# A change to a kernel

A Trainium2 kernel in Tile. Each change is traced through the code before it is run; then its result is given, and at the end why.

## The inputs

From the reference program:

~~~python
kernel_name = 'mk_adaln_ffn_d1_seqx_r2_2e9d1d'
~~~

The reference program's inputs, by name, type and shape:

~~~text
x: float32 [8, 512, 2048]
itok_B_0_23: int32 [8]
L0_cond_W: float32 [2048, 2048]
L0_cond_b: float32 [2048]
L0_cond_lora_As: float32 [32, 2048, 16]
L0_cond_lora_Bs: float32 [32, 16, 2048]
L0_ffn_route_w: float32 [8, 2048]
L0_ffn_A: float32 [8, 16, 2048]
L0_ffn_Bw: float32 [8, 2048, 16]
~~~

## The kernel

This version passes the check below.

~~~python
from contextlib import ExitStack
import concourse.bass as bass
import concourse.tile as tile
from concourse import mybir
from concourse.bass import ds, ts
from concourse.masks import make_identity
from concourse._compat import with_exitstack
F32 = mybir.dt.float32
I32 = mybir.dt.int32
ALU = mybir.AluOpType
AX = mybir.AxisListType
COND_SCALING = 2.0
@with_exitstack
def kernel_body(
    ctx: ExitStack,
    tc: tile.TileContext,
    x: bass.AP,
    itok: bass.AP,
    w: bass.AP,
    bias: bass.AP,
    cond_a: bass.AP,
    cond_b: bass.AP,
    proj: bass.AP,
    ffn_b: bass.AP,
    out: bass.AP,
):
    nc = tc.nc
    P = 128
    Q = 32
    NQ = P // Q
    B, T, D = x.shape
    DO = w.shape[0]
    NP = proj.shape[1]
    ER = ffn_b.shape[0]
    E = NP - ER
    R = ER // E
    NJ = D // P
    NO = DO // P
    DQ = D // NQ
    U = 256
    UPB = T // U
    NU = B * UPB
    TPU = U // P
    NG = U // Q
    GJ = 4
    PH = P // 2
    HB = B // 2
    assert B * R == P and ER == P
    const = ctx.enter_context(tc.tile_pool(name="const", bufs=1))
    cpool = ctx.enter_context(tc.tile_pool(name="cpool", bufs=6))
    rpool = ctx.enter_context(tc.tile_pool(name="rpool", bufs=4))
    xpool = ctx.enter_context(tc.tile_pool(name="xpool", bufs=5))
    dpool = ctx.enter_context(tc.tile_pool(name="dpool", bufs=2))
    small = ctx.enter_context(tc.tile_pool(name="small", bufs=2))
    ps_s = ctx.enter_context(tc.tile_pool(name="ps_s", bufs=2, space=bass.MemoryType.PSUM))
    def chunked(copy, dst, src):
        copy(
            dst.rearrange("p j (i a) -> p j i a", a=Q),
            src.rearrange("p (i j a) -> p j i a", i=NQ, a=Q),
        )
    ctx.enter_context(tc.manual_schedule())
    it_i = const.tile([P, B], I32, name="it_i")
    nc.gpsimd.dma_start(out=it_i, in_=itok.to_broadcast([P, B]))
    pj = cpool.tile([P, NO, NP], F32, tag="c", name="pj")
    proj_v = proj.rearrange("(c p) e -> p c e", p=P)
    bias_sb = const.tile([P, NO], F32, name="bias_sb")
    fb = const.tile([P, NJ, P], F32, name="fb")
    w_tiles = []
    def load_w(oc):
        wt = rpool.tile([P, D], F32, tag="r", name=f"w_{oc}")
        nc.sync.dma_start(out=wt, in_=w[ts(oc, P), :])
        w_tiles.append(wt)
    units = [UPB * (b + h * HB) + k for b in range(HB) for h in range(2) for k in range(UPB)]
    x_tiles = {}
    def rows_of(dram, u):
        b, k = divmod(u, UPB)
        return dram[b, ts(k, U), :].rearrange("(g t) (i d) -> i t g d", t=Q, i=NQ)
    def load_x(u):
        xt = xpool.tile([P, NG, DQ], F32, tag="x", name=f"x_{u}")
        src = rows_of(x, u)
        for i, eng in ((0, nc.sync), (2, nc.scalar), (1, nc.sync), (3, nc.scalar)):
            eng.dma_start(out=xt[ts(i, Q)], in_=src[i])
        x_tiles[u] = xt
    nc.scalar.dma_start(out=pj[:, :2], in_=proj_v[:, :2])
    load_w(0)
    nc.scalar.dma_start(out=pj[:, 2:], in_=proj_v[:, 2:])
    nc.scalar.dma_start(out=bias_sb, in_=bias)
    for oc in range(1, 4):
        load_w(oc)
    ident = const.tile([P, P], F32, name="ident")
    make_identity(nc, ident)
    own_i = const.tile([P, B], I32, name="own_i")
    nc.gpsimd.iota(own_i, pattern=[[-R, B]], base=0, channel_multiplier=1)
    own = const.tile([P, B], F32, name="own")
    nc.vector.tensor_copy(own, own_i)
    ge0 = const.tile([P, B], F32, name="ge0")
    nc.vector.tensor_scalar(ge0, own, 0.0, None, ALU.is_ge)
    mask = const.tile([P, B], F32, name="mask")
    nc.vector.tensor_scalar(mask, own, float(R - 1), None, ALU.is_le)
    nc.vector.tensor_tensor(mask, mask, ge0, ALU.mult)
    rank_i = const.tile([P, E], I32, name="rank_i")
    nc.gpsimd.iota(rank_i, pattern=[[-1, E]], base=E, channel_multiplier=0)
    rank = const.tile([P, E], F32, name="rank")
    nc.vector.tensor_copy(rank, rank_i)
    it_f = const.tile([P, B], F32, name="it_f")
    nc.vector.tensor_scalar(it_f, it_i, float(R), None, ALU.mult)
    nc.vector.tensor_tensor(it_f, it_f, own, ALU.add)
    nc.vector.tensor_tensor(it_f, it_f, mask, ALU.mult)
    row_f = const.tile([P, 1], F32, name="row_f")
    nc.vector.tensor_reduce(row_f, it_f, AX.X, ALU.add)
    row_i = const.tile([P, 1], I32, name="row_i")
    nc.vector.tensor_copy(row_i, row_f)
    raw = [xpool.tile([P, 2, D], F32, tag="x", name=f"raw_{k}") for k in range(2)]
    ad_b = raw[0][:, 0, :]
    nc.gpsimd.indirect_dma_start(
        out=ad_b,
        out_offset=None,
        in_=cond_b,
        in_offset=bass.IndirectOffsetOnAxis(ap=row_i, axis=0),
    )
    ad_ar = raw[0][:, 1, :]
    nc.gpsimd.indirect_dma_start(
        out=ad_ar,
        out_offset=None,
        in_=cond_a,
        in_offset=bass.IndirectOffsetOnAxis(ap=row_i, axis=0),
    )
    ad_a = const.tile([P, NJ, P], F32, name="ad_a")
    chunked(nc.gpsimd.tensor_copy, ad_a, ad_ar)
    c_sb = cpool.tile([P, NJ, NP], F32, tag="c", name="c_sb")
    GRP = 512 // NP
    groups = [(j0, min(GRP, NJ - j0)) for j0 in range(0, NJ, GRP)]
    c0b = const.tile([P, NP], F32, name="c0b")
    gm = const.tile([P, B, NP], F32, name="gm")
    with tc.tile_pool(name="ps_c", bufs=len(groups), space=bass.MemoryType.PSUM) as ps_c:
        pcs = [
            ps_c.tile([P, GRP, NP], F32, tag="pc", name=f"pc_{j0}") for j0, n in groups
        ]
        def fold_w(oc):
            wv = dpool.tile([P, NJ, P], F32, tag="d", name=f"wv_{oc}")
            chunked(nc.scalar.copy, wv, w_tiles[oc])
            for pc, (j0, n) in zip(pcs, groups):
                for k in range(n):
                    nc.tensor.matmul(
                        pc[:, k, :],
                        wv[:, j0 + k, :],
                        pj[:, oc, :],
                        start=(oc == 0 and k == 0),
                        stop=(oc == NO - 1),
                        skip_group_check=True,
                    )
                if oc == NO - 1:
                    nc.scalar.copy(c_sb[:, j0 : j0 + n, :], pc[:, :n, :])
        def fold_bias():
            pb = ps_s.tile([1, NP], F32, tag="s", name="pb")
            for oc in range(NO):
                nc.tensor.matmul(
                    pb,
                    bias_sb[:, oc : oc + 1],
                    pj[:, oc, :],
                    start=(oc == 0),
                    stop=(oc == NO - 1),
                )
            c0 = const.tile([1, NP], F32, name="c0")
            nc.vector.tensor_copy(c0, pb)
            nc.gpsimd.partition_broadcast(c0b, c0)
        ad_bT = raw[1][:, 1, :].rearrange("p (c q) -> p c q", q=P)
        def turn_adapters(g):
            pt = ps_s.tile([P, 4, P], F32, tag="s", name=f"pbT_{g}")
            for k in range(4):
                nc.tensor.transpose(pt[:, k, :], ad_b[:, ts(4 * g + k, P)], ident)
            nc.scalar.copy(ad_bT[:, 4 * g : 4 * g + 4, :], pt)
        def project_adapters():
            pg = ps_s.tile([P, NP], F32, tag="s", name="pg")
            for oc in range(NO):
                nc.tensor.matmul(
                    pg,
                    ad_bT[:, oc, :],
                    pj[:, oc, :],
                    start=(oc == 0),
                    stop=(oc == NO - 1),
                )
            g_sb = const.tile([P, NP], F32, name="g_sb")
            nc.vector.tensor_copy(g_sb, pg)
            for b in range(B):
                nc.vector.tensor_scalar(
                    gm[:, b, :], g_sb, mask[:, b : b + 1], COND_SCALING, ALU.mult, ALU.mult
                )
        for oc in range(NO):
            fold_w(oc)
            if oc + 4 < NO:
                load_w(oc + 4)
            if oc == 2:
                fbr = raw[1][:, 0, :]
                nc.scalar.dma_start(out=fbr, in_=ffn_b)
                chunked(nc.gpsimd.tensor_copy, fb, fbr)
            if oc in (3, 6, 9):
                load_x(units[oc // 3 - 1])
            if oc == 7:
                fold_bias()
            if oc in (8, 9, 10, 11):
                turn_adapters(oc - 8)
            if oc == 12:
                project_adapters()
                load_x(units[3])
    ps_m = ctx.enter_context(tc.tile_pool(name="ps_m", bufs=2, space=bass.MemoryType.PSUM))
    ps_d = ctx.enter_context(tc.tile_pool(name="ps_d", bufs=2, space=bass.MemoryType.PSUM))
    m_tiles = {}
    def fold_adapters(b):
        pair = (b, b + HB)
        for bb in pair:
            m_tiles[bb] = cpool.tile([P, NJ, NP], F32, tag="c", name=f"m_{bb}")
        for j0, n in groups:
            pms = [
                ps_m.tile([P, GRP, NP], F32, tag="m", name=f"pm_{bb}_{j0}") for bb in pair
            ]
            for k in range(n):
                for h, bb in enumerate(pair):
                    nc.tensor.matmul(
                        pms[h][:, k, :],
                        ad_a[ts(h, PH), j0 + k, :],
                        gm[ts(h, PH), bb, :],
                        start=True,
                        stop=True,
                    )
            for h, bb in enumerate(pair):
                nc.vector.tensor_tensor(
                    m_tiles[bb][:, j0 : j0 + n, :],
                    c_sb[:, j0 : j0 + n, :],
                    pms[h][:, :n, :],
                    ALU.add,
                )
    xT_tiles = {}
    wh_tiles = {}
    whT_tiles = {}
    def turn_x(u, t):
        xT = rpool.tile([P, NJ, P], F32, tag="r", name=f"xT_{u}_{t}")
        nc.vector.transpose(
            xT.rearrange("p j (g t) -> p g j t", t=Q),
            x_tiles[u][:, ts(t, NQ), :].rearrange("p g (j a) -> p g j a", a=Q),
        )
        xT_tiles[u, t] = xT
    def heads(u, t):
        xT = xT_tiles.pop((u, t))
        m = m_tiles[u // UPB]
        ph = ps_s.tile([P, NP], F32, tag="s", name=f"ph_{u}_{t}")
        for j in range(NJ):
            nc.tensor.matmul(
                ph, xT[:, j, :], m[:, j, :], start=(j == 0), stop=(j == NJ - 1)
            )
        n = f"{u}_{t}"
        hl = small.tile([P, NP], F32, tag="hl", name=f"hl_{n}")
        nc.vector.tensor_tensor(hl, ph, c0b, ALU.add)
        top = small.tile([P, 1], F32, tag="top", name=f"top_{n}")
        nc.vector.tensor_reduce(top, hl[:, ER:NP], AX.X, ALU.max)
        key = small.tile([P, E], F32, tag="key", name=f"key_{n}")
        nc.vector.tensor_scalar(key, hl[:, ER:NP], top, None, ALU.is_equal)
        nc.vector.tensor_tensor(key, key, rank, ALU.mult)
        win = small.tile([P, 1], F32, tag="win", name=f"win_{n}")
        nc.vector.tensor_reduce(win, key, AX.X, ALU.max)
        rw = small.tile([P, E], F32, tag="rw", name=f"rw_{n}")
        nc.vector.tensor_scalar(rw, rank, win, top, ALU.is_equal, ALU.mult)
        wh = small.tile([P, ER], F32, tag="wh", name=f"wh_{n}")
        nc.vector.tensor_tensor(
            wh.rearrange("p (e r) -> p e r", r=R),
            hl[:, :ER].rearrange("p (e r) -> p e r", r=R),
            rw.unsqueeze(2).to_broadcast([P, E, R]),
            ALU.mult,
        )
        wh_tiles[u, t] = wh
    def turn_heads(u):
        pw = ps_s.tile([P, TPU, P], F32, tag="s", name=f"pw_{u}")
        for t in range(TPU):
            nc.tensor.transpose(pw[:, t, :], wh_tiles.pop((u, t)), ident)
        whT = small.tile([P, U], F32, tag="whT", name=f"whT_{u}")
        nc.scalar.copy(whT.rearrange("p (t q) -> p t q", q=P), pw)
        whT_tiles[u] = whT
    def delta(u, j0):
        pd = ps_d.tile([P, GJ, U], F32, tag="d", name=f"pd_{u}_{j0}")
        for k in range(GJ):
            nc.tensor.matmul(pd[:, k, :], fb[:, j0 + k, :], whT_tiles[u], start=True, stop=True)
        dl = dpool.tile([P, NG, GJ * Q], F32, tag="d", name=f"dl_{u}_{j0}")
        nc.vector.transpose(
            dl.rearrange("p g (k a) -> p k g a", a=Q),
            pd.rearrange("p k (g t) -> p k g t", t=Q),
        )
        xs = x_tiles[u][:, :, ds(j0 * Q, GJ * Q)]
        nc.gpsimd.tensor_tensor(xs, xs, dl, ALU.add)
    def store(u):
        xt = x_tiles.pop(u)
        dst = rows_of(out, u)
        for i, eng in ((0, nc.sync), (2, nc.gpsimd), (1, nc.sync), (3, nc.gpsimd)):
            eng.dma_start(out=dst[i], in_=xt[ts(i, Q)])
    fold_adapters(0)
    for t in range(TPU):
        turn_x(units[0], t)
    for n in range(NU + 1):
        u = units[n] if n < NU else None
        v = units[n - 1] if n else None
        w_ = units[n + 1] if n + 1 < NU else None
        if u is not None:
            heads(u, 0)
        if v is not None:
            delta(v, 0)
            delta(v, GJ)
        if w_ is not None:
            turn_x(w_, 0)
        if u is not None:
            heads(u, 1)
        if v is not None:
            delta(v, 2 * GJ)
            delta(v, 3 * GJ)
            store(v)
            if n + 3 < NU:
                load_x(units[n + 3])
        if w_ is not None:
            turn_x(w_, 1)
        if u is not None:
            turn_heads(u)
            if n % (2 * UPB) == 2 * UPB - 2 and n // (2 * UPB) + 1 < HB:
                fold_adapters(n // (2 * UPB) + 1)
def kernel(
    x,
    itok_B_0_23,
    L0_cond_W,
    L0_cond_b,
    L0_cond_lora_As,
    L0_cond_lora_Bs,
    L0_ffn_route_w,
    L0_ffn_A,
    L0_ffn_Bw,
):
    import numpy as np
    import concourse.bacc as bacc
    from concourse.bass_utils import run_bass_kernel_spmd
    slots, d, r = L0_cond_lora_As.shape
    e, do, _ = L0_ffn_Bw.shape
    laid = {
        "x": np.asarray(x),
        "itok": np.asarray(itok_B_0_23).reshape(1, -1),
        "w": np.asarray(L0_cond_W),
        "bias": np.asarray(L0_cond_b).reshape(-1, 128).T,
        "cond_a": np.asarray(L0_cond_lora_As).transpose(0, 2, 1).reshape(slots * r, d),
        "cond_b": np.asarray(L0_cond_lora_Bs).reshape(slots * r, -1),
        "proj": np.concatenate(
            [np.asarray(L0_ffn_A).reshape(e * r, -1), np.asarray(L0_ffn_route_w)]
        ).T,
        "ffn_b": np.asarray(L0_ffn_Bw).transpose(0, 2, 1).reshape(e * r, do),
    }
    nc = bacc.Bacc("TRN2", target_bir_lowering=False, num_devices=1)
    arrays, args = {}, []
    for name, a in laid.items():
        a = np.ascontiguousarray(a)
        arrays[f"in_{name}_dram"] = a
        args.append(
            nc.dram_tensor(
                f"in_{name}_dram", a.shape, mybir.dt.from_np(a.dtype), kind="ExternalInput"
            ).ap()
        )
    args.append(nc.dram_tensor("out_0_dram", x.shape, F32, kind="ExternalOutput").ap())
    with tile.TileContext(nc) as tc:
        kernel_body(tc, *args)
    res = run_bass_kernel_spmd(nc, [arrays], core_ids=[0])
    return res.results[0]["out_0_dram"]
~~~

## The check

Each version is built for the chip and then run in the instruction-level simulator with its race detector on. The run must end, and the outputs must be finite and agree with the reference within bounds. A version can fail by a data race, a semaphore race, a deadlock, NaN or inf, wrong values, a read of memory that it has not written, or a refusal by the build. The simulator fills memory that was never written with NaN and refuses most reads of bytes that still belong to an earlier tile. Tile gives a tile its slot at its first write; tiles of one tag take their slots in the order in which the code first writes them, while other ready work may be reordered; a deadlock over slots is found when the kernel is built.

## Change 1, to the kernel above

~~~diff
--- before.py
+++ after.py
@@ -41,56 +41,63 @@
     UPB = T // U
     NU = B * UPB
     TPU = U // P
+    NT = NU * TPU
     NG = U // Q
+    HJ = NJ // 2
     GJ = 4
-    PH = P // 2
-    HB = B // 2
-    assert B * R == P and ER == P
+    NA = NP + R
+    assert B * R == P and ER == P and DO == D and B == 2 * NQ
     const = ctx.enter_context(tc.tile_pool(name="const", bufs=1))
-    cpool = ctx.enter_context(tc.tile_pool(name="cpool", bufs=6))
     rpool = ctx.enter_context(tc.tile_pool(name="rpool", bufs=4))
     xpool = ctx.enter_context(tc.tile_pool(name="xpool", bufs=5))
-    dpool = ctx.enter_context(tc.tile_pool(name="dpool", bufs=2))
+    dpool = ctx.enter_context(tc.tile_pool(name="dpool", bufs=3))
     small = ctx.enter_context(tc.tile_pool(name="small", bufs=2))
     ps_s = ctx.enter_context(tc.tile_pool(name="ps_s", bufs=2, space=bass.MemoryType.PSUM))
-    def chunked(copy, dst, src):
-        copy(
-            dst.rearrange("p j (i a) -> p j i a", a=Q),
-            src.rearrange("p (i j a) -> p j i a", i=NQ, a=Q),
-        )
     ctx.enter_context(tc.manual_schedule())
     it_i = const.tile([P, B], I32, name="it_i")
     nc.gpsimd.dma_start(out=it_i, in_=itok.to_broadcast([P, B]))
-    pj = cpool.tile([P, NO, NP], F32, tag="c", name="pj")
-    proj_v = proj.rearrange("(c p) e -> p c e", p=P)
-    bias_sb = const.tile([P, NO], F32, name="bias_sb")
-    fb = const.tile([P, NJ, P], F32, name="fb")
+    pj = const.tile([P, NO, NP], F32, name="pj")
+    proj_v = proj.rearrange("(i j a) e -> j i a e", i=NQ, a=Q)
+    w_v = w.rearrange("(i j a) d -> j i a d", i=NQ, a=Q)
+    def load_pj(j):
+        nc.sync.dma_start(out=pj[:, j, :], in_=proj_v[j])
     w_tiles = []
-    def load_w(oc):
-        wt = rpool.tile([P, D], F32, tag="r", name=f"w_{oc}")
-        nc.sync.dma_start(out=wt, in_=w[ts(oc, P), :])
+    def load_w(j):
+        wt = rpool.tile([P, D], F32, tag="r", name=f"w_{j}")
+        nc.sync.dma_start(out=wt, in_=w_v[j])
         w_tiles.append(wt)
-    units = [UPB * (b + h * HB) + k for b in range(HB) for h in range(2) for k in range(UPB)]
+    load_pj(0)
+    load_w(0)
+    load_pj(1)
+    load_w(1)
+    for j in (2, 3):
+        load_pj(j)
+    load_w(2)
+    for j in (4, 5):
+        load_pj(j)
+    load_w(3)
     x_tiles = {}
     def rows_of(dram, u):
         b, k = divmod(u, UPB)
-        return dram[b, ts(k, U), :].rearrange("(g t) (i d) -> i t g d", t=Q, i=NQ)
+        return dram[b, ts(k, U), :].rearrange("(g t) (i d) -> g i t d", t=Q, i=NQ)
     def load_x(u):
         xt = xpool.tile([P, NG, DQ], F32, tag="x", name=f"x_{u}")
         src = rows_of(x, u)
-        for i, eng in ((0, nc.sync), (2, nc.scalar), (1, nc.sync), (3, nc.scalar)):
-            eng.dma_start(out=xt[ts(i, Q)], in_=src[i])
+        for g in range(NG):
+            nc.sync.dma_start(out=xt[:, g, :], in_=src[g])
         x_tiles[u] = xt
-    nc.scalar.dma_start(out=pj[:, :2], in_=proj_v[:, :2])
-    load_w(0)
-    nc.scalar.dma_start(out=pj[:, 2:], in_=proj_v[:, 2:])
-    nc.scalar.dma_start(out=bias_sb, in_=bias)
-    for oc in range(1, 4):
-        load_w(oc)
     ident = const.tile([P, P], F32, name="ident")
     make_identity(nc, ident)
+    warm = const.tile([P, 1], F32, name="warm")
+    nc.scalar.copy(warm, ident[:, :1])
     own_i = const.tile([P, B], I32, name="own_i")
     nc.gpsimd.iota(own_i, pattern=[[-R, B]], base=0, channel_multiplier=1)
+    quad_i = const.tile([P, NQ, 2], I32, name="quad_i")
+    nc.gpsimd.iota(
+        quad_i, pattern=[[1 - 2 * R * NQ, NQ], [-R * NQ, 2]], base=0, channel_multiplier=NQ
+    )
+    rank_i = const.tile([P, E], I32, name="rank_i")
+    nc.gpsimd.iota(rank_i, pattern=[[-1, E]], base=E, channel_multiplier=0)
     own = const.tile([P, B], F32, name="own")
     nc.vector.tensor_copy(own, own_i)
     ge0 = const.tile([P, B], F32, name="ge0")
@@ -98,48 +105,84 @@
     mask = const.tile([P, B], F32, name="mask")
     nc.vector.tensor_scalar(mask, own, float(R - 1), None, ALU.is_le)
     nc.vector.tensor_tensor(mask, mask, ge0, ALU.mult)
-    rank_i = const.tile([P, E], I32, name="rank_i")
-    nc.gpsimd.iota(rank_i, pattern=[[-1, E]], base=E, channel_multiplier=0)
     rank = const.tile([P, E], F32, name="rank")
     nc.vector.tensor_copy(rank, rank_i)
-    it_f = const.tile([P, B], F32, name="it_f")
-    nc.vector.tensor_scalar(it_f, it_i, float(R), None, ALU.mult)
-    nc.vector.tensor_tensor(it_f, it_f, own, ALU.add)
-    nc.vector.tensor_tensor(it_f, it_f, mask, ALU.mult)
-    row_f = const.tile([P, 1], F32, name="row_f")
-    nc.vector.tensor_reduce(row_f, it_f, AX.X, ALU.add)
-    row_i = const.tile([P, 1], I32, name="row_i")
+    quad = const.tile([P, B], F32, name="quad")
+    nc.vector.tensor_copy(quad, quad_i.rearrange("p i h -> p (i h)"))
+    nc.vector.tensor_tensor(quad, quad, mask, ALU.mult)
+    base = const.tile([P, 1], F32, name="base")
+    nc.vector.tensor_reduce(base, quad, AX.X, ALU.add)
+    odd = const.tile([P, 1], F32, name="odd")
+    nc.vector.tensor_reduce(
+        odd, mask.rearrange("p (i h) -> p h i", h=2)[:, 1, :], AX.X, ALU.add
+    )
+    it_f = const.tile([P, NQ, 2], F32, name="it_f")
+    nc.vector.tensor_scalar(
+        it_f, it_i.rearrange("p (k h) -> p k h", h=2), float(R * NQ), None, ALU.mult
+    )
+    row_f = const.tile([P, NQ], F32, name="row_f")
+    nc.vector.tensor_tensor(row_f, it_f[:, :, 1], it_f[:, :, 0], ALU.subtract)
+    nc.vector.tensor_scalar(row_f, row_f, odd, base, ALU.mult, ALU.add)
+    nc.vector.tensor_tensor(row_f, row_f, it_f[:, :, 0], ALU.add)
+    row_i = const.tile([P, NQ], I32, name="row_i")
     nc.vector.tensor_copy(row_i, row_f)
     raw = [xpool.tile([P, 2, D], F32, tag="x", name=f"raw_{k}") for k in range(2)]
-    ad_b = raw[0][:, 0, :]
-    nc.gpsimd.indirect_dma_start(
-        out=ad_b,
-        out_offset=None,
-        in_=cond_b,
-        in_offset=bass.IndirectOffsetOnAxis(ap=row_i, axis=0),
-    )
-    ad_ar = raw[0][:, 1, :]
-    nc.gpsimd.indirect_dma_start(
-        out=ad_ar,
-        out_offset=None,
-        in_=cond_a,
-        in_offset=bass.IndirectOffsetOnAxis(ap=row_i, axis=0),
-    )
-    ad_a = const.tile([P, NJ, P], F32, name="ad_a")
-    chunked(nc.gpsimd.tensor_copy, ad_a, ad_ar)
-    c_sb = cpool.tile([P, NJ, NP], F32, tag="c", name="c_sb")
+    def gather(k, table):
+        v = raw[0][:, k, :].rearrange("p (k d) -> p k d", k=NQ)
+        for m in range(NQ):
+            nc.gpsimd.indirect_dma_start(
+                out=v[:, m, :],
+                out_offset=None,
+                in_=table.rearrange("s (i d) -> (s i) d", i=NQ),
+                in_offset=bass.IndirectOffsetOnAxis(ap=row_i[:, m : m + 1], axis=0),
+            )
+        return v
+    ad_br = gather(0, cond_b)
+    ad_ar = gather(1, cond_a)
+    bias_o = const.tile([P, NO], F32, name="bias_o")
+    nc.gpsimd.dma_start(out=bias_o, in_=bias)
+    fbr = raw[1][:, 0, :]
+    nc.gpsimd.dma_start(out=fbr, in_=ffn_b)
+    s16 = const.tile([P, R], F32, name="s16")
+    nc.vector.tensor_reduce(s16, ident.rearrange("p (b r) -> p r b", r=R), AX.X, ALU.add)
+    sel = const.tile([P, NQ, Q], F32, name="sel")
+    nc.vector.memset(sel, 0.0)
+    nc.vector.tensor_copy(sel[:, :, :R], s16.unsqueeze(1).to_broadcast([P, NQ, R]))
+    one = const.tile([P, NQ, Q], F32, name="one")
+    nc.vector.memset(one, 0.0)
+    nc.vector.memset(one[:, :, R : R + 1], 1.0)
+    hls = []
+    for k in range(2):
+        h = const.tile([P, Q], F32, name=f"hls_{k}")
+        nc.vector.memset(h, 0.0)
+        nc.vector.memset(h[:, R : R + 1], 1.0)
+        hls.append(h)
+    cm = const.tile([P, NJ, NA + R], F32, name="cm")
+    ad_aT = const.tile([P, NJ, P], F32, name="ad_aT")
+    ad_bT = raw[1][:, 1, :].rearrange("p (j q) -> p j q", q=P)
+    fb = const.tile([P, NJ, P], F32, name="fb")
+    g4 = const.tile([P, B, NP], F32, name="g4")
     GRP = 512 // NP
     groups = [(j0, min(GRP, NJ - j0)) for j0 in range(0, NJ, GRP)]
-    c0b = const.tile([P, NP], F32, name="c0b")
-    gm = const.tile([P, B, NP], F32, name="gm")
+    def turn(dst, src, h):
+        nc.vector.transpose(
+            dst[:, ts(h, HJ), :].rearrange("p j (g t) -> p g j t", t=Q),
+            src.rearrange("p g (j a) -> p g j a", a=Q)[:, :, ts(h, HJ), :],
+        )
+    def chunked(copy, dst, src, h):
+        copy(
+            dst[:, ts(h, HJ), :].rearrange("p j (i a) -> p j i a", a=Q),
+            src.rearrange("p (i j a) -> p j i a", i=NQ, a=Q)[:, ts(h, HJ)],
+        )
     with tc.tile_pool(name="ps_c", bufs=len(groups), space=bass.MemoryType.PSUM) as ps_c:
         pcs = [
             ps_c.tile([P, GRP, NP], F32, tag="pc", name=f"pc_{j0}") for j0, n in groups
         ]
         def fold_w(oc):
             wv = dpool.tile([P, NJ, P], F32, tag="d", name=f"wv_{oc}")
-            chunked(nc.scalar.copy, wv, w_tiles[oc])
-            for pc, (j0, n) in zip(pcs, groups):
+            chunked(nc.scalar.copy, wv, w_tiles[oc], 0)
+            chunked(nc.vector.tensor_copy, wv, w_tiles[oc], 1)
+            for q, (pc, (j0, n)) in enumerate(zip(pcs, groups)):
                 for k in range(n):
                     nc.tensor.matmul(
                         pc[:, k, :],
@@ -150,175 +193,213 @@
                         skip_group_check=True,
                     )
                 if oc == NO - 1:
-                    nc.scalar.copy(c_sb[:, j0 : j0 + n, :], pc[:, :n, :])
-        def fold_bias():
-            pb = ps_s.tile([1, NP], F32, tag="s", name="pb")
-            for oc in range(NO):
-                nc.tensor.matmul(
-                    pb,
-                    bias_sb[:, oc : oc + 1],
-                    pj[:, oc, :],
-                    start=(oc == 0),
-                    stop=(oc == NO - 1),
-                )
-            c0 = const.tile([1, NP], F32, name="c0")
-            nc.vector.tensor_copy(c0, pb)
-            nc.gpsimd.partition_broadcast(c0b, c0)
-        ad_bT = raw[1][:, 1, :].rearrange("p (c q) -> p c q", q=P)
-        def turn_adapters(g):
-            pt = ps_s.tile([P, 4, P], F32, tag="s", name=f"pbT_{g}")
-            for k in range(4):
-                nc.tensor.transpose(pt[:, k, :], ad_b[:, ts(4 * g + k, P)], ident)
-            nc.scalar.copy(ad_bT[:, 4 * g : 4 * g + 4, :], pt)
+                    copy = nc.scalar.copy if q % 2 == 0 else nc.vector.tensor_copy
+                    copy(cm[:, j0 : j0 + n, R:NA], pc[:, :n, :])
+        bias_q = const.tile([P, NJ], F32, name="bias_q")
+        bp = const.tile([P, NP], F32, name="bp")
+        def turn_bias():
+            for i in range(NQ):
+                for k in range(NQ):
+                    nc.gpsimd.tensor_copy(
+                        bias_q[ts(i, Q)].rearrange("p (h k) -> p k h", k=NQ)[:, k, :],
+                        bias_o[ts(k, Q), ts(i, NQ)],
+                    )
+        def fold_bias(js):
+            for j in js:
+                if j == 0:
+                    nc.vector.tensor_scalar(bp, pj[:, 0, :], bias_q[:, :1], None, ALU.mult)
+                else:
+                    nc.vector.scalar_tensor_tensor(
+                        bp, pj[:, j, :], bias_q[:, j : j + 1], bp, ALU.mult, ALU.add
+                    )
+        gm = const.tile([P, B, NP], F32, name="gm")
+        c0q = const.tile([P, NP], F32, name="c0q")
         def project_adapters():
             pg = ps_s.tile([P, NP], F32, tag="s", name="pg")
-            for oc in range(NO):
+            for j in range(NO):
                 nc.tensor.matmul(
-                    pg,
-                    ad_bT[:, oc, :],
-                    pj[:, oc, :],
-                    start=(oc == 0),
-                    stop=(oc == NO - 1),
+                    pg, ad_bT[:, j, :], pj[:, j, :], start=(j == 0), stop=(j == NO - 1)
                 )
-            g_sb = const.tile([P, NP], F32, name="g_sb")
-            nc.vector.tensor_copy(g_sb, pg)
             for b in range(B):
                 nc.vector.tensor_scalar(
-                    gm[:, b, :], g_sb, mask[:, b : b + 1], COND_SCALING, ALU.mult, ALU.mult
+                    gm[:, b, :], pg, mask[:, b : b + 1], COND_SCALING, ALU.mult, ALU.mult
                 )
+            pb = ps_s.tile([P, NP], F32, tag="s", name="pb")
+            nc.tensor.matmul(
+                pb, one.rearrange("p i s -> p (i s)"), bp, start=True, stop=True
+            )
+            nc.scalar.copy(c0q, pb)
+        def spread_adapters(b0):
+            n = min(GRP, B - b0)
+            pq = ps_s.tile([P, GRP, NP], F32, tag="s", name=f"pq_{b0}")
+            nc.tensor.matmul(
+                pq[:, :n, :],
+                sel.rearrange("p i s -> p (i s)"),
+                gm[:, b0 : b0 + n, :],
+                start=True,
+                stop=True,
+            )
+            nc.vector.tensor_tensor(
+                g4[:, b0 : b0 + n, :],
+                pq[:, :n, :],
+                c0q.unsqueeze(1).to_broadcast([P, n, NP]),
+                ALU.add,
+            )
         for oc in range(NO):
             fold_w(oc)
             if oc + 4 < NO:
+                if oc + 6 < NO:
+                    load_pj(oc + 6)
                 load_w(oc + 4)
             if oc == 2:
-                fbr = raw[1][:, 0, :]
-                nc.scalar.dma_start(out=fbr, in_=ffn_b)
-                chunked(nc.gpsimd.tensor_copy, fb, fbr)
-            if oc in (3, 6, 9):
-                load_x(units[oc // 3 - 1])
-            if oc == 7:
-                fold_bias()
-            if oc in (8, 9, 10, 11):
-                turn_adapters(oc - 8)
+                turn_bias()
+            if oc in (4, 5):
+                chunked(nc.gpsimd.tensor_copy, fb, fbr, oc - 4)
+            if oc in (5, 6):
+                turn(ad_bT, ad_br, oc - 5)
+            if oc in (7, 8):
+                turn(ad_aT, ad_ar, oc - 7)
+            if oc in (9, 10):
+                fold_bias(range(8 * (oc - 9), 8 * (oc - 8)))
+            if oc in (7, 9, 11):
+                load_x((oc - 7) // 2)
             if oc == 12:
                 project_adapters()
-                load_x(units[3])
-    ps_m = ctx.enter_context(tc.tile_pool(name="ps_m", bufs=2, space=bass.MemoryType.PSUM))
+            if oc in (13, 14, 15):
+                spread_adapters(GRP * (oc - 13))
+            if oc == 13:
+                for b in range(2):
+                    nc.scalar.copy(
+                        cm[:, :, ds(b * NA, R)], ad_aT[:, :, ts(b, R)]
+                    )
+    ps_h = ctx.enter_context(tc.tile_pool(name="ps_h", bufs=2, space=bass.MemoryType.PSUM))
     ps_d = ctx.enter_context(tc.tile_pool(name="ps_d", bufs=2, space=bass.MemoryType.PSUM))
-    m_tiles = {}
-    def fold_adapters(b):
-        pair = (b, b + HB)
-        for bb in pair:
-            m_tiles[bb] = cpool.tile([P, NJ, NP], F32, tag="c", name=f"m_{bb}")
-        for j0, n in groups:
-            pms = [
-                ps_m.tile([P, GRP, NP], F32, tag="m", name=f"pm_{bb}_{j0}") for bb in pair
-            ]
-            for k in range(n):
-                for h, bb in enumerate(pair):
-                    nc.tensor.matmul(
-                        pms[h][:, k, :],
-                        ad_a[ts(h, PH), j0 + k, :],
-                        gm[ts(h, PH), bb, :],
-                        start=True,
-                        stop=True,
-                    )
-            for h, bb in enumerate(pair):
-                nc.vector.tensor_tensor(
-                    m_tiles[bb][:, j0 : j0 + n, :],
-                    c_sb[:, j0 : j0 + n, :],
-                    pms[h][:, :n, :],
-                    ALU.add,
-                )
     xT_tiles = {}
+    ph_tiles = {}
+    hT_tiles = {}
     wh_tiles = {}
+    pw_tiles = {}
     whT_tiles = {}
-    def turn_x(u, t):
-        xT = rpool.tile([P, NJ, P], F32, tag="r", name=f"xT_{u}_{t}")
-        nc.vector.transpose(
-            xT.rearrange("p j (g t) -> p g j t", t=Q),
-            x_tiles[u][:, ts(t, NQ), :].rearrange("p g (j a) -> p g j a", a=Q),
-        )
-        xT_tiles[u, t] = xT
-    def heads(u, t):
-        xT = xT_tiles.pop((u, t))
-        m = m_tiles[u // UPB]
-        ph = ps_s.tile([P, NP], F32, tag="s", name=f"ph_{u}_{t}")
-        for j in range(NJ):
+    dl_tiles = {}
+    def batch_of(t):
+        return t // (TPU * UPB)
+    def turn_x(t, h):
+        if t >= NT:
+            return
+        if h == 0:
+            xT_tiles[t] = rpool.tile([P, NJ, P], F32, tag="r", name=f"xT_{t}")
+        u, k = divmod(t, TPU)
+        turn(xT_tiles[t], x_tiles[u][:, ts(k, NQ), :], h)
+    def heads(t, h):
+        s = batch_of(t) % 2
+        if h == 0:
+            ph_tiles[t] = ps_h.tile([P, NA], F32, tag="h", name=f"ph_{t}")
+        for j in range(h * HJ, (h + 1) * HJ):
             nc.tensor.matmul(
-                ph, xT[:, j, :], m[:, j, :], start=(j == 0), stop=(j == NJ - 1)
-            )
-        n = f"{u}_{t}"
-        hl = small.tile([P, NP], F32, tag="hl", name=f"hl_{n}")
-        nc.vector.tensor_tensor(hl, ph, c0b, ALU.add)
-        top = small.tile([P, 1], F32, tag="top", name=f"top_{n}")
-        nc.vector.tensor_reduce(top, hl[:, ER:NP], AX.X, ALU.max)
-        key = small.tile([P, E], F32, tag="key", name=f"key_{n}")
-        nc.vector.tensor_scalar(key, hl[:, ER:NP], top, None, ALU.is_equal)
-        nc.vector.tensor_tensor(key, key, rank, ALU.mult)
-        win = small.tile([P, 1], F32, tag="win", name=f"win_{n}")
+                ph_tiles[t],
+                xT_tiles[t][:, j, :],
+                cm[:, j, ds(s * R, NA)],
+                start=(j == 0),
+                stop=(j == NJ - 1),
+            )
+    def turn_low(t):
+        s = batch_of(t) % 2
+        nc.scalar.copy(hls[t % 2][:, :R], ph_tiles[t][:, ds(s * NP, R)])
+        hT = small.tile([P, Q], F32, tag="hT", name=f"hT_{t}")
+        nc.vector.transpose(hT, hls[t % 2])
+        hT_tiles[t] = hT
+    def add_low(t):
+        b = batch_of(t)
+        s = b % 2
+        hT = hT_tiles.pop(t)
+        for i in range(NQ):
+            nc.tensor.matmul(
+                ph_tiles[t][ts(i, Q), ds((1 - s) * R, NP)],
+                hT[ts(i, Q), :],
+                g4[ts(i, Q), b, :],
+                start=False,
+                stop=True,
+                skip_group_check=True,
+                tile_position=(i * Q, i * Q),
+            )
+    def route(t):
+        s = batch_of(t) % 2
+        ph = ph_tiles.pop(t)[:, ds((1 - s) * R, NP)]
+        top = small.tile([P, 1], F32, tag="top", name=f"top_{t}")
+        nc.vector.tensor_reduce(top, ph[:, ER:NP], AX.X, ALU.max)
+        key = small.tile([P, E], F32, tag="key", name=f"key_{t}")
+        nc.vector.scalar_tensor_tensor(key, ph[:, ER:NP], top, rank, ALU.is_equal, ALU.mult)
+        win = small.tile([P, 1], F32, tag="win", name=f"win_{t}")
         nc.vector.tensor_reduce(win, key, AX.X, ALU.max)
-        rw = small.tile([P, E], F32, tag="rw", name=f"rw_{n}")
+        rw = small.tile([P, E], F32, tag="rw", name=f"rw_{t}")
         nc.vector.tensor_scalar(rw, rank, win, top, ALU.is_equal, ALU.mult)
-        wh = small.tile([P, ER], F32, tag="wh", name=f"wh_{n}")
+        wh = small.tile([P, ER], F32, tag="wh", name=f"wh_{t}")
         nc.vector.tensor_tensor(
             wh.rearrange("p (e r) -> p e r", r=R),
-            hl[:, :ER].rearrange("p (e r) -> p e r", r=R),
+            ph[:, :ER].rearrange("p (e r) -> p e r", r=R),
             rw.unsqueeze(2).to_broadcast([P, E, R]),
             ALU.mult,
         )
-        wh_tiles[u, t] = wh
-    def turn_heads(u):
-        pw = ps_s.tile([P, TPU, P], F32, tag="s", name=f"pw_{u}")
-        for t in range(TPU):
-            nc.tensor.transpose(pw[:, t, :], wh_tiles.pop((u, t)), ident)
-        whT = small.tile([P, U], F32, tag="whT", name=f"whT_{u}")
-        nc.scalar.copy(whT.rearrange("p (t q) -> p t q", q=P), pw)
-        whT_tiles[u] = whT
-    def delta(u, j0):
-        pd = ps_d.tile([P, GJ, U], F32, tag="d", name=f"pd_{u}_{j0}")
+        wh_tiles[t] = wh
+    def turn_heads(t):
+        u, k = divmod(t, TPU)
+        pw = ps_s.tile([P, P], F32, tag="s", name=f"pw_{t}")
+        nc.tensor.transpose(pw, wh_tiles.pop(t), ident)
+        if k == 0:
+            whT_tiles[u] = small.tile([P, U], F32, tag="whT", name=f"whT_{u}")
+        nc.scalar.copy(whT_tiles[u][:, ts(k, P)], pw)
+    def delta(u, q):
+        pd = ps_d.tile([P, GJ, U], F32, tag="d", name=f"pd_{u}_{q}")
         for k in range(GJ):
-            nc.tensor.matmul(pd[:, k, :], fb[:, j0 + k, :], whT_tiles[u], start=True, stop=True)
-        dl = dpool.tile([P, NG, GJ * Q], F32, tag="d", name=f"dl_{u}_{j0}")
+            nc.tensor.matmul(
+                pd[:, k, :], fb[:, GJ * q + k, :], whT_tiles[u], start=True, stop=True
+            )
+        dl_tiles[u, q] = pd
+    def add_delta(u, q):
+        pd = dl_tiles.pop((u, q))
+        dl = dpool.tile([P, NG, GJ * Q], F32, tag="d", name=f"dl_{u}_{q}")
         nc.vector.transpose(
             dl.rearrange("p g (k a) -> p k g a", a=Q),
             pd.rearrange("p k (g t) -> p k g t", t=Q),
         )
-        xs = x_tiles[u][:, :, ds(j0 * Q, GJ * Q)]
+        xs = x_tiles[u][:, :, ts(q, GJ * Q)]
         nc.gpsimd.tensor_tensor(xs, xs, dl, ALU.add)
-    def store(u):
-        xt = x_tiles.pop(u)
-        dst = rows_of(out, u)
-        for i, eng in ((0, nc.sync), (2, nc.gpsimd), (1, nc.sync), (3, nc.gpsimd)):
-            eng.dma_start(out=dst[i], in_=xt[ts(i, Q)])
-    fold_adapters(0)
-    for t in range(TPU):
-        turn_x(units[0], t)
-    for n in range(NU + 1):
-        u = units[n] if n < NU else None
-        v = units[n - 1] if n else None
-        w_ = units[n + 1] if n + 1 < NU else None
-        if u is not None:
-            heads(u, 0)
-        if v is not None:
-            delta(v, 0)
-            delta(v, GJ)
-        if w_ is not None:
-            turn_x(w_, 0)
-        if u is not None:
-            heads(u, 1)
-        if v is not None:
-            delta(v, 2 * GJ)
-            delta(v, 3 * GJ)
-            store(v)
-            if n + 3 < NU:
-                load_x(units[n + 3])
-        if w_ is not None:
-            turn_x(w_, 1)
-        if u is not None:
-            turn_heads(u)
-            if n % (2 * UPB) == 2 * UPB - 2 and n // (2 * UPB) + 1 < HB:
-                fold_adapters(n // (2 * UPB) + 1)
+        if q == NQ - 1:
+            xt = x_tiles.pop(u)
+            dst = rows_of(out, u)
+            for g in range(NG):
+                nc.sync.dma_start(out=dst[g], in_=xt[:, g, :])
+            if u + 5 < NU:
+                load_x(u + 5)
+    def piece(n):
+        n -= 2 * TPU + 1
+        return divmod(n, NQ) if 0 <= n < NQ * NU else None
+    load_x(3)
+    load_x(4)
+    for h in range(2):
+        turn_x(0, h)
+    for n in range(2 * NT + 2 * TPU + 1):
+        t, h = divmod(n, 2)
+        if t < NT:
+            heads(t, h)
+        if h == 0 and 0 < t <= NT:
+            route(t - 1)
+        if piece(n - 1):
+            add_delta(*piece(n - 1))
+        turn_x(t + 1, h)
+        if piece(n):
+            delta(*piece(n))
+        if h == 0 and 0 < t <= NT:
+            turn_heads(t - 1)
+        if h == 1 and t < NT:
+            turn_low(t)
+            add_low(t)
+            b, k = divmod(t, TPU * UPB)
+            if k == 0 and 0 < b < B - 1:
+                nc.scalar.copy(
+                    cm[:, :, ds((b + 1) % 2 * NA, R)], ad_aT[:, :, ts(b + 1, R)]
+                )
+    add_delta(*piece(2 * NT + 2 * TPU))
 def kernel(
     x,
     itok_B_0_23,
~~~

### Trace

1. Hunks in order.
   - Setup: `cpool` goes, `dpool` has 3 slots, and `NT`, `HJ` and `NA` appear.
   - Loads: `pj` and `w` take a new row order (i j a); these and `x` are all on sync.
   - Index arithmetic: `quad_i`, `base`, `odd` and a `row_i` of 4 columns, with eight indirect gathers.
   - New constants: `sel`, `one`, `hls`, `cm`, `ad_aT`, `g4`.
   - Fold loop: `fold_w` splits its copy over ACT and DVE, the bias moves to DVE, and `spread_adapters` is new.
   - Main loop: `ps_h` replaces `ps_m`, with `turn_low`, `add_low`, `route`, and split `delta`/`add_delta`.

2. Shapes. B = 2·NQ = 8, so R = 16, ER = 128, E = 8, NP = 136, NA = 152. The fold schedule covers j = 0..15 with bias ranges 0..7 and 8..15, which fits D = 2048, NJ = NO = 16, DQ = 512. Then `GRP` = 3 and there are six groups.

3. Do the banks fit? During folding `ps_c` takes 6 and `ps_s` 2. Afterwards `ps_s` has 2, `ps_h` 2 (608 B each), and `ps_d` 2 tiles of 4 KiB, so 4 banks. Both total 8. SBUF: six 8.5 KiB `cpool` slots go, and about 37 KiB of constants and one 8 KiB slot arrive, so growth is no concern.

4. Does the gather fetch the right rows? Take p = 32i + 16h + r. `quad_i` gives 4p + i(1−128) − 64h = 4r + i at the masked column, so `base` = 4r + i and `odd` = h. `row_f[:, k]` is 64·itok[2k+h] + 4r + i. In the table viewed as (s i) d, that is quarter i of adapter row r of batch 2k+h. For p = 37 (i=1, h=0, r=5) and k = 3: 64·itok[6] + 21, as wanted. The indices are exact in fp32.

5. Does `turn` put it where the matmul expects? The source partition is (i t), free (g, j, a). 32×32 blocks give partition (i a), j, column g·32+t, holding element i·512 + j·32 + a. `w_v`, `proj_v` and the chunked `wv` use that same decomposition. The contraction indices match.

6. Is any `pj` chunk read before it is loaded? Chunks 0..5 come first, and trips 0..9 load 6..15. `fold_w(oc)` needs only chunk oc. `fold_bias` at oc = 9 reads 0..7; at oc = 10 it reads 8..15, already issued at trip 9. All are written first.

7. Bias order. `bias_o[p,c]` = bias[128c+p]. Index 512i + 32(4h+k) + a gives c = 4i+h, p = 32k+a, which is what `bias_o[ts(k, Q), ts(i, NQ)]` reads into column 4h+k. Every byte of `bias_q` is written. The source and destination quadrants differ on GpSimd. The operand starts are multiples of 32; the Trainium skill names no refusal for a single-input copy of this kind.

8. `g4`. `s16[q,r]` is 1 when q mod 16 = r, so `sel` copies the masked adapter rows of batch b into rows 0..15 of each quadrant, zeros below. `one` puts the summed `bp` in row 16 of each. The calls at 13, 14, 15 cover batches 0–2, 3–5, 6–7. `pq` is the only PSUM input of the add.

9. Does the alternating layout of `cm` line up? Even batches read columns 0..151: A low at 0..15, C at 16..151. Odd batches read 16..167: C first, A at 152..167. `turn_low` reads offset 0 or 136, and `add_low` writes offset 16 or 0. `b*NA` is 0 or 152, and evacuation fills 16..151. At the first tile of b = 1, batch 2's A goes into slot 0 after batch 0's last heads, and Tile tracks that overlap. At b = 6, batch 7 goes to slot 1. Nothing is read unwritten.

10. Low-rank add. `hls` has zeros, a one at column 16, then 16 copied columns. The block transpose gives `hT[(i s), t]`, so each K=32, M=32 matmul adds adapter plus bias for its 32 tokens. `start=False` follows the `start=(j == 0)` chain over the same bank and all four quadrants, whose bits for columns 0..151 are set. By the Trainium skill's PSUM page the write accumulates there. No other `first_mm` hits that bank in between, since the next tile uses the other `ps_h` slot.

11. Do the four row tiles collide? `ph_tiles[t][ts(i, Q), ...]` with `tile_position=(i * Q, i * Q)` puts four different row tiles into one bank, possibly at once. The Trainium skill's PSUM page quotes AWS saying different row tiles may not access one bank simultaneously, while its measured error is for one bank × quadrant. Here the quadrants are 0, 1, 2, 3, each written once. The measured rule, guarding by bank × quadrant, is satisfied; the stricter wording leaves a residual risk. The old code gave its two row tiles separate banks, so that habit is gone.

12. Reads around it: ACT's copy precedes `add_low` through `hT`, and DVE's `route` follows by bank-level dependence. `route` uses one PSUM tensor per instruction.

13. Slots. `ph`: heads(t+1) at n = 2t+2 needs `route(t-1)`, traced at n = 2t. `whT_u` is completed at n = 4u+4, read from 4u+5 to 4u+8, and its slot is rewritten at 4u+10. `pd` is evacuated one trip after `delta`. The x tiles: raw_0, raw_1, x0, x1, x2, then x3 and x4 after the last raw reads at oc 8 and 12. `load_x(u + 5)` follows the store of u on sync at n = 4u+9, and its first turn is at about n = 4u+18. No wait points forward.

14. Last trips: n reaches 4·NU+4, whose piece is (NU−1, 3); the closing `add_delta` consumes that one. `turn_x` returns at NT. `(0, 0)` is a non-empty tuple, so the first piece is not skipped.

15. DMA shapes: `src[g]` is [4, 32, 512] against [128, 512]. The element counts and order agree, but whether the builder wants equal ranks is not printed. `w_v[j]` and `proj_v[j]` are alike.

16. Weighing: layouts, indices, slots and ordering all close. The riskiest access is the four diagonal matmuls of step 11, closed by `ts(i, Q)` on the output, which gives each its own quadrant. The forecast is a pass, with a bank conflict as the leading alternative.

Verdict before the run: it passes the check (chance of passing: 71 in 100).

### Result

The version passed the check.

## Why change 1 passed

A near version read memory that it had not written, or went out of bounds:

~~~text
RuntimeError: Attempt to read data for sbuf tensor g4_175 (id: 38) accessed memory that's uninitialized
~~~

From that version to this one:

~~~diff
--- before.py
+++ after.py
@@ -266,5 +266,5 @@
             if oc == 12:
                 project_adapters()
-            if oc in (13, 14):
+            if oc in (13, 14, 15):
                 spread_adapters(GRP * (oc - 13))
             if oc == 13:
@@ -273,5 +273,4 @@
                         cm[:, :, ds(b * NA, R)], ad_aT[:, :, ts(b, R)]
                     )
-                turn_x0 = True
     ps_h = ctx.enter_context(tc.tile_pool(name="ps_h", bufs=2, space=bass.MemoryType.PSUM))
     ps_d = ctx.enter_context(tc.tile_pool(name="ps_d", bufs=2, space=bass.MemoryType.PSUM))
@@ -401,6 +400,4 @@
                     cm[:, :, ds((b + 1) % 2 * NA, R)], ad_aT[:, :, ts(b + 1, R)]
                 )
-                if b == 2:
-                    pass
     add_delta(*piece(2 * NT + 2 * TPU))
 def kernel(
~~~

`g4` is filled in pieces by `spread_adapters`, away from where it is read, so its coverage could most easily have broken. `add_low` reads `g4[ts(i, Q), b, :]` for every batch b.

`GRP = 512 // NP` is 3 with NP = 136. Each call writes batches `b0` to `b0 + n - 1`, with n the smaller of 3 and `B - b0`. `if oc in (13, 14, 15):` gives b0 = 0, 3, 6, so batches 0–2, 3–5 and 6–7: all eight.

The near version had `if oc in (13, 14):`. It wrote only 0–5, and the message says a read of `g4` "accessed memory that's uninitialized". The message does not name the reader; it is likely the `add_low` matmul of the first tile of batch 6. The deciding rule comes from the check as printed, which fails a read of unwritten memory, and from the loop counts in the code.

The four `add_low` matmuls also hold: `ph_tiles[t][ts(i, Q), ds((1 - s) * R, NP)]` keeps each in its own quadrant, and the earlier chain with `start=(j == 0)` has set the bits there. The simulator accepted them. On the chip, not run: the Trainium skill's PSUM page quotes AWS against different row tiles in one bank, while its measured error is for one bank and one quadrant.

The trace in hindsight. The forecast was right. Step 8 decided the point the near run tested: "The calls at 13, 14, 15 cover batches 0–2, 3–5, 6–7". Step 11 carried the main doubt. Step 3 is false: "about 37 KiB of constants". `pj` 8704, `cm` 10752, `ad_aT` 8192 and `g4` 4352 bytes, with 2636 for the small ones, make 34636 bytes, about 34 KiB; its conclusion stands. The other numbers recount correctly. Steps 7 and 15 left open a builder refusal of the cross-quadrant copy and of the [4, 32, 512] DMA source; the pass settles both for the build. The row-tile doubt of step 11 is settled in the simulator only.

To carry over. When a table is filled in groups on chosen loop trips, list the entries each trip writes, the short last group included, and compare them with every index read later.
